# A change to a kernel

A Trainium2 kernel in raw Bass. Each change is traced through the code before it is run; then its result is given, and at the end why.

## The inputs

From the reference program:

~~~python
kernel_name = 'mk_flamingo_gated_d1_seqx_r4_95a286'
~~~

The reference program's inputs, by name, type and shape:

~~~text
x: float32 [8, 512, 256]
ctx_1024: float32 [8, 512, 256]
g_xattn: float32 [1]
g_ffn: float32 [1]
L0_xattn_Wq: float32 [256, 256]
L0_xattn_bq: float32 [256]
L0_xattn_Wk: float32 [256, 256]
L0_xattn_bk: float32 [256]
L0_xattn_Wv: float32 [256, 256]
L0_xattn_bv: float32 [256]
L0_xattn_Wo: float32 [256, 256]
L0_xattn_bo: float32 [256]
L0_ffn_clip_x: float32 [1]
L0_ffn_clip_down: float32 [1]
L0_ffn_w_gate: float32 [704, 256]
L0_ffn_w_up: float32 [704, 256]
L0_ffn_w_down: float32 [256, 704]
~~~

## The kernel

This version passes the check below. Parts that the changes do not touch are left out, as marked.

~~~python
from contextlib import ExitStack
import numpy as np
import concourse.bass as bass
from concourse import mybir
F32 = mybir.dt.float32
BF16 = mybir.dt.bfloat16
ALU = mybir.AluOpType
ACT = mybir.ActivationFunctionType
AX = mybir.AxisListType
B, S, D = 8, 512, 256
H, HD = 16, 16
INNER = 704
P = 128
NT = B * S // P
TPB = S // P
KC = D // P
HPU = 4
UPB = H // HPU
NU = B * UPB
TERMS_Q = (0, 0, 0, 1, 1, 2)
TERMS_K = (0, 1, 2, 0, 1, 0)
NTERM = len(TERMS_Q)
ROWS = NTERM * HD
MROWS = 2
EPS = 1e-5
QMAX = 127.0
MAGIC = 12582912.0
SCALE = HD ** -0.5
NI = INNER // P
REST = INNER - NI * P
NIC = NI + 1
NROW = 2 * NIC + KC * NIC * P // D
PAIRS = NT // 8
SLOTS = 2 * NI + 1
DMA = 16
def over_batches(eng, body, count, peel_last):
    body(0)
    with eng.Fori(1, count - 1 if peel_last else count) as b:
        body(b)
    if peel_last:
        body(count - 1)
def wait_if(eng, sem, value):
    if not isinstance(value, int) or value > 0:
        eng.wait_ge(sem, value)
def is_first(b):
    return isinstance(b, int) and b == 0
def beyond_second(b):
    return not isinstance(b, int) or b >= 2
def is_last(b):
    return isinstance(b, int) and b == B - 1
def build(nc, a, scratch, out_dram):
    top = ExitStack()
    with top:
        def sb(stack, name, shape, dt=F32):
            return stack.enter_context(nc.sbuf_tensor(name, shape, dt))
        def ps(stack, name, shape, dt=F32):
            return stack.enter_context(nc.psum_tensor(name, shape, dt))
        def sem(name):
            return top.enter_context(nc.semaphore(name))
        X = sb(top, "X", [P, NT, D])
        V = sb(top, "V", [P, NT, D])
# ... lines 62 to 72 left out
        wf = sb(top, "wf", [P, NROW, D])
# ... lines 74 to 79 left out
        WD = NROW - KC
# ... lines 81 to 85 left out
        LN_CONST = (0.5, 0.25, 1.0 / D, EPS, -0.5)
# ... lines 87 to 92 left out
        LN_STEPS = 9
# ... lines 94 to 114 left out
        def ln_power(eng, k, b):
            eng.wait_ge(ln_step[k], LN_STEPS * (b + 1))
            nc.gpsimd.tensor_tensor(rstd[:, bass.ds(TPB * b, TPB)], ln_tmp[k][7][:], ln_const[:, 4, :], ALU.pow).then_inc(ln_ready[k], 1)
# ... lines 118 to 127 left out
        NLOAD = 2 * NTERM * DMA
        def load_unit(sp, b, g, which=(0, 1)):
            both = ((k6[g], TERMS_K, 2), (q6[g], TERMS_Q, 0))
            for dst, terms, c0 in (both[w] for w in which):
                for t, n in enumerate(terms):
                    src = scratch[n, c0 + g // 2, (g % 2) * 64:(g % 2) * 64 + 64, bass.ds(b * S, S)]
                    sp.dma_start(dst[t * HD:(t + 1) * HD, :, :], src.rearrange("(h d) t -> d h t", d=HD)).then_inc(unit_in[g], DMA)
# ... lines 135 to 186 left out
        NSTORE = 3 * DMA
        def lag(b, i, n):
            return TPB * b + (i - n)
        def tiles(eng, step, lags):
            def body(b):
                for i in range(TPB):
                    step(TPB * b + i, i, False)
            over_batches(eng, body, B, False)
            for i in range(lags):
                step(NT + i, i, True)
        def behind(T, n):
            return not isinstance(T, int) or T >= n
        CONSTS = 6
# ... lines 200 to 204 left out
                def store(b, hf):
                    wait_if(sp, lo_ready, TPB * b + 2 * hf + 2)
                    for n in range(3):
                        sp.dma_start(scr_v[n, :, :, bass.ds(b * S + hf * 2 * P, 2 * P)], parts[hf][n][:]).then_inc(stored[hf], DMA)
                def body(b, unit=None):
                    for hf in range(2):
                        if not is_first(b):
                            sp.wait_ge(v_ready, TPB * (b - 1) + 2 * hf + 2)
                            sp.dma_start(ctx[hf][:], ctx_v[:, :, bass.ds(b * S + hf * 2 * P, 2 * P)]).then_inc(ctx_in[hf], DMA)
                            store(b - 1, hf)
                        if unit is not None:
                            load_unit(sp, 0, unit, (hf,))
                x_v = a["x"].rearrange("(t p) d -> p t d", p=P)
                def load_x(i, lo, hi):
                    sp.dma_start(X[:, lo:hi, :], x_v[:, lo:hi, :]).then_inc(x_in[i], DMA)
# ... lines 220 to 287 left out
                def body(b):
                    for i in range(TPB):
                        step(TPB * b + i, b, i, False)
# ... lines 291 to 318 left out
                def body(b):
                    for i in range(TPB):
                        step(TPB * b + i, b, i, 0)
# ... lines 322 to 358 left out
                def statistics(b, i):
                    for t in (2 * i, 2 * i + 1):
                        nc.vector.bn_stats(stats[:, bass.ds(TPB * b + t, 1), :].rearrange("p o s -> p (o s)"),
                                           X[:, bass.ds(TPB * b + t, 1), :].rearrange("p o d -> p (o d)")).then_inc(stats_ready[0], 1)
# ... lines 363 to 417 left out
                def step(T, i, tail):
                    if behind(T, 1) and tail < 2:
                        q = (i - 1) % 2
                        pool.wait_ge(rot_ready, T)
                        if behind(T, 3):
                            pool.wait_ge(qkT_ready, T - 2)
                        nc.gpsimd.tensor_tensor(qk[q][:], rc[q][:], rs[q][:], ALU.add).then_inc(roped, 1)
                    if behind(T, 2):
                        j = (i - 2) % TPB
                        pool.wait_ge(mid_ready, T - 1)
                        nc.gpsimd.tensor_tensor(parts[j // 2][2][:, :, (j % 2) * P:(j % 2 + 1) * P], r1[i % 2][:],
                                                parts[j // 2][1][:, :, (j % 2) * P:(j % 2 + 1) * P], ALU.subtract).then_inc(lo_ready, 1)
                def body(b):
                    for i in range(TPB):
                        step(TPB * b + i, i, 0)
                        if i == 2 and not is_last(b):
                            ln_power(pool, 0, b + 1)
# ... lines 435 to 502 left out
        def bank(i):
            return i % 3 if i < 15 else 1
        def wait_bank_read(eng, read, u, i):
            n = 16 * u + i
            back = {0: 4, 1: 2, 2: 4, 15: 2}.get(i, 3)
            if not isinstance(n, int) or n >= back:
                eng.wait_ge(read, n - back + 1)
        NWT = 5
        mx_bf = [m[:].bitcast(BF16).rearrange("p (n q) -> p n q", q=P) for m in mx_ps]
        tail_ps = [mx_ps[1][:], mx_ps[2][:]]
        def is_tail(b):
            return isinstance(b, int) and b == B
        with nc.Block() as block:
            @block.sync
            def _(sp):
                def max_rows(n, g):
                    sp.wait_ge(mrow_ready, n + 1)
                    for i in range(MROWS):
                        sp.dma_start(q6[g][ROWS + i:ROWS + i + 1, :, :].rearrange("o h (t p) -> o (h t) p", p=P),
                                     mrow[g % 2][i * HPU * TPB:(i + 1) * HPU * TPB, :]).then_inc(mrow_in[g], DMA)
                def body(b):
                    for g in range(UPB):
                        u = UPB * b + g
                        nb, ng = (b + 1, g - 1) if g else (b, 3)
                        if not (is_last(b) and g):
                            if not (is_first(b) and g == 0):
                                sp.wait_ge(st_ready, 16 * u)
                            load_unit(sp, nb, ng)
                        if not (is_last(b) and g == 3):
                            max_rows(u + 1, (g + 1) % UPB)
# ... lines 533 to 539 left out
                def max_taken(b, g):
                    pe.wait_ge(mrow_ready, UPB * b + g + 2)
                def scores(b, g, kt, h):
                    u, i = UPB * b + g, HPU * kt + h
                    wait_bank_read(pe, exp_done, u, i)
                    nc.tensor.matmul(st_ps[bank(i)][:], k6[g][:, h, kt * P:(kt + 1) * P], q6[g][:, h, :], start=True, stop=True).then_inc(st_ready, 1)
                def query_scores(b, g, h, qt):
                    i = TPB * h + qt
                    wait_bank_read(pe, mx_read, UPB * b + g, i)
                    nc.tensor.matmul(mx_ps[bank(i)][:], q6[g][0:ROWS, h, qt * P:(qt + 1) * P], k6[g][0:ROWS, h, :],
                                     start=True, stop=True).then_inc(mx_ready, 1)
                def weigh(b, g, kt):
                    u = UPB * b + g
                    pe.wait_ge(exp_done, 16 * u + HPU * (kt + 1))
                    if kt == 0:
                        pe.wait_ge(v_unit, u + 1)
                        if not (is_first(b) and g == 0):
                            pe.wait_ge(oT_ready, u)
                    for h in range(HPU):
                        last = nc.tensor.matmul(pv_ps[32 * h:32 * h + 32, :], v_u[g % 2][:, kt, h, :], prob[kt % 2][:, h, :],
                                                start=(kt == 0), stop=(kt == TPB - 1))
                    last.then_inc(pv_done, 1)
                def max_transpose(b, g):
                    u = UPB * b + g
                    pe.wait_ge(msplit_ready, u + 2)
                    if is_first(b) and g < 2:
                        wait_if(pe, mrow_ready, u + 1)
                    else:
                        pe.wait_ge(attn_ready, u - 1)
                    nc.tensor.transpose(misc_ps[0:2 * HPU * TPB, 0:P // 2].bitcast(BF16),
                                        msplit[(g + 1) % 2][:].rearrange("p n c -> p (n c)"), identb[:]).then_inc(maxT_ready, 1)
                jobs = [wfq[:, w * NIC + i, c * P:(c + 1) * P] for w in range(2) for c in range(KC) for i in range(NIC)]
                jobs += [wdq[:, c, i * P:(i + 1) * P] for i in range(NIC) for c in range(KC)]
                def weight_transpose(n):
                    pe.wait_ge(w_int, 1)
                    pe.wait_ge(mx_read, 16 * NU)
                    wait_if(pe, wT_kept, n - 1)
                    for i, src in enumerate(jobs[8 * n:8 * n + 8]):
                        last = nc.tensor.transpose(mx_bf[n % 2][:, i, :], src, identb[:])
                    last.then_inc(wT_ready, 1)
                def down_scales():
                    pe.wait_ge(diag_ready, KC)
                    pe.wait_ge(wT_kept, 4)
                    for c in range(KC):
                        last = nc.tensor.matmul(mx_ps[1][:, c * P:(c + 1) * P], onesf[:], diag[:, c, :], start=True, stop=True, skip_group_check=True)
                    last.then_inc(ds_ready, 1)
# ... lines 586 to 682 left out
                def exps(b, g, kt, hs):
                    s = TPB * (UPB * b + g) + kt
                    for h in hs:
                        act.wait_ge(st_ready, HPU * s + h + 1)
                        if h == 0 and not (is_first(b) and g == 0 and kt < 2):
                            act.wait_ge(pv_done, s - 1)
                        nc.scalar.activation(prob[kt % 2][:, h, :], st_ps[bank(HPU * kt + h)][:], ACT.Exp, scale=SCALE).then_inc(exp_done, 1)
                def take_max(b, g):
                    act.wait_ge(maxT_ready, UPB * b + g + 2)
                    nc.scalar.activation(mrow[(g + 1) % 2][:], misc_ps[0:2 * HPU * TPB, 0:P // 2].bitcast(BF16), ACT.Copy).then_inc(mrow_ready, 1)
                def take_out(b, g):
                    u = UPB * b + g
                    act.wait_ge(pv_done, TPB * u)
                    if not (is_first(b) and g <= 1):
                        act.wait_ge(outT_ready, u - 1)
                    nc.scalar.activation(oT[:], pv_ps[:], ACT.Copy).then_inc(oT_ready, 1)
                def take_attn(b, hf):
                    act.wait_ge(atT_ready, 2 * (b - 1) + hf + 1)
                    src = mx_ps[0] if is_tail(b) and hf else misc_ps
                    nc.scalar.activation(attnT[:, hf].rearrange("p t c q -> p (t c q)"), src[:], ACT.Copy).then_inc(attnT_ready, 1)
                def body(b):
                    for g in range(UPB):
                        for kt in range(TPB):
                            if kt == 1 and not (is_first(b) and g == 0):
                                take_out(b, g)
                            exps(b, g, kt, (0, 1))
                            if kt == 1 and not (is_last(b) and g == 3):
                                take_max(b, g)
                            if kt >= 2 and g == 1 and not is_first(b):
                                take_attn(b, kt - 2)
                            exps(b, g, kt, (2, 3))
                take_max(0, -1)
                over_batches(act, body, B, True)
                take_out(B, 0)
                for hf in range(2):
                    take_attn(B, hf)
            @block.vector
            def _(dve):
                def maxima(b, g, h, qts):
                    for qt in qts:
                        n = 16 * (UPB * b + g) + 4 * h + qt
                        dve.wait_ge(mx_ready, n + 1)
                        nc.vector.tensor_reduce(negm[g % 2][:, h * TPB + qt:h * TPB + qt + 1], mx_ps[bank(TPB * h + qt)][:], op=ALU.max,
                                                axis=AX.X, negate=True).then_inc(mx_read, 1)
                def normalise(b, g):
                    n = UPB * b + g - 1
                    dve.wait_ge(outT_ready, n)
                    src = misc_ps[:].rearrange("p (t h e) -> p t h e", t=TPB, h=HPU)
                    nc.vector.reciprocal(recip[:], src[:, :, :, HD]).then_inc(recip_ready, 1)
                    dve.wait_ge(recip_ready, n)
                    og = (g - 2) % UPB
                    dst = attn[:, :, og * HPU * HD:(og + 1) * HPU * HD].rearrange("p t (h d) -> p t h d", d=HD)
                    nc.vector.tensor_tensor(dst, src[:, :, :, 0:HD], recip[:].unsqueeze(3).broadcast_to([P, TPB, HPU, HD]), ALU.mult)\
                        .then_inc(attn_ready, 1)
                def residual(b, hf):
                    dve.wait_ge(wo_ready, 2 * (b - 1) + hf + 1)
                    dve.wait_ge(xb_ready, b)
                    xt = X[:, bass.ds(TPB * (b - 1) + 2 * hf, 2), :]
                    src = tail_ps[hf] if is_tail(b) else misc_ps[:]
                    nc.vector.tensor_tensor(xt, src.rearrange("p (t d) -> p t d", t=2), xt, ALU.add).then_inc(x1_ready, 1)
                def x1_statistics(b, hf):
                    dve.wait_ge(x1_ready, 2 * (b - 1) + hf + 1)
                    for t in range(2):
                        T = TPB * (b - 1) + 2 * hf + t
                        nc.vector.bn_stats(stats[:, bass.ds(T, 1), :].rearrange("p o s -> p (o s)"),
                                           X[:, bass.ds(T, 1), :].rearrange("p o d -> p (o d)")).then_inc(stats_ready[1], 1)
                def x1_normalise(b):
                    dve.wait_ge(ln_ready[1], b + 1)
                    for t in range(TPB):
                        T = TPB * b + t
                        nc.vector.tensor_scalar(V[:, bass.ds(T, 1), :].rearrange("p o d -> p (o d)"), X[:, bass.ds(T, 1), :].rearrange("p o d -> p (o d)"),
                                                mean[:, bass.ds(T, 1)], rstd[:, bass.ds(T, 1)], ALU.subtract, ALU.mult).then_inc(xn_done, 1)
                def x1_largest(b):
                    dve.wait_ge(xn_done, TPB * (b + 1))
                    nc.vector.tensor_reduce(xmax[:, bass.ds(b, 1)], V[:, bass.ds(TPB * b, TPB), :], op=ALU.max, axis=AX.XY, apply_absolute_value=True)
                def body(b):
                    for g in range(UPB):
                        mb, mg = (b, g + 2) if g < 2 else (b + 1, g - 2)
                        ahead = not (is_last(b) and g >= 2)
                        for kt in range(TPB):
                            if ahead:
                                maxima(mb, mg, kt, (0, 1))
                            if kt == 0 and not (is_first(b) and g < 2):
                                normalise(b, g)
                            if kt == 2 and g >= 2 and not is_first(b):
                                residual(b, g - 2)
                            if ahead:
                                maxima(mb, mg, kt, (2, 3))
                            if kt == 3 and g >= 2 and not is_first(b):
                                x1_statistics(b, g - 2)
                            if g == 1 and kt == 2 and beyond_second(b):
                                x1_largest(b - 2)
                            if is_last(b) and g >= 2 and 4 * (g - 2) + kt < NWT:
                                keep_weights(4 * (g - 2) + kt)
                            if is_last(b) and g == 3 and kt == 1:
                                dve.wait_ge(ds_ready, 1)
                                nc.vector.tensor_scalar(dscale[:], mx_ps[1][:, 0:D], tanhg[:, 1:2], None, ALU.mult).then_inc(ds_read, 1)
                pieces = [(wgT[:].rearrange("p c (i q) -> p (c i) q", q=P), 0, 12), (wuT[:].rearrange("p c (i q) -> p (c i) q", q=P), 12, 24),
                          (wdT[:].rearrange("p i (c q) -> p (i c) q", q=P), 24, 36)]
                def keep_weights(n):
                    dve.wait_ge(wT_ready, n + 1)
                    for dst, lo, hi in pieces:
                        s0, s1 = max(lo, 8 * n), min(hi, 8 * n + 8)
                        if s0 < s1:
                            last = nc.vector.tensor_copy(dst[:, s0 - lo:s1 - lo, :], mx_bf[n % 2][:, s0 - 8 * n:s1 - 8 * n, :])
                    last.then_inc(wT_kept, 1)
                for c in range(KC):
                    nc.vector.tensor_scalar(bv_rep[:, c, :], onesf[:], bv_col[:, c:c + 1], None, ALU.mult).then_inc(bv_ready, 1)
                nc.vector.tensor_scalar(woT[:], wo_raw[:], tanhg[:, 0:1], None, ALU.mult).then_inc(bv_ready, 1)
                for h in range(HPU):
                    maxima(0, 0, h, range(TPB))
                dve.wait_ge(wobv_ready, 1)
                nc.vector.tensor_tensor(bo_b[:], misc_ps[:, 0:D], bo_raw[:], ALU.add).then_inc(bo_ready, 1)
                for h in range(HPU):
                    maxima(0, 1, h, range(TPB))
                dve.wait_ge(bo_ready, 1)
                nc.vector.tensor_scalar(bo_b[:], bo_b[:], tanhg[:, 0:1], None, ALU.mult).then_inc(bo_ready, 1)
                for c in range(KC):
                    nc.vector.tensor_scalar(diag[:, c, :], ident[:], wscale[:, WD + c:WD + c + 1], None, ALU.mult).then_inc(diag_ready, 1)
                body(0)
                body(1)
                with dve.Fori(2, B - 1) as b:
                    body(b)
                body(B - 1)
                normalise(B, 0)
                normalise(B, 1)
                x1_normalise(B - 2)
                x1_largest(B - 2)
                for hf in range(2):
                    residual(B, hf)
                    x1_statistics(B, hf)
                x1_normalise(B - 1)
                x1_largest(B - 1)
            @block.gpsimd
            def _(pool):
                for i in range(2):
                    nc.gpsimd.memset(v_u[i][:, :, :, HD:32], 0.0).then_inc(v_blank, 1)
                pool.wait_ge(v_blank, 2)
                for i in range(2):
                    nc.gpsimd.memset(v_u[i][:, :, :, HD:HD + 1], 1.0).then_inc(v_blank, 1)
                def split_max(b, g):
                    u = UPB * b + g
                    pool.wait_ge(mx_read, 16 * u + 16)
                    if not (is_first(b) and g < 2):
                        pool.wait_ge(maxT_ready, u - 1)
                    nc.gpsimd.tensor_tensor(msplit[g % 2][:, 0, :], negm[g % 2][:], onesf[:, 0:HPU * TPB], ALU.mult).then_inc(msplit_step, 1)
                    pool.wait_ge(msplit_step, u + 1)
                    nc.gpsimd.tensor_tensor(msplit[g % 2][:, 1, :], negm[g % 2][:], msplit[g % 2][:, 0, :], ALU.subtract).then_inc(msplit_ready, 1)
                def unit_values(b, g):
                    u = UPB * b + g
                    if not (is_first(b) and g < 2):
                        pool.wait_ge(pv_done, TPB * (u - 1))
                    src = V[:, bass.ds(TPB * b, TPB), g * HPU * HD:(g + 1) * HPU * HD].rearrange("p t (h d) -> p t h d", d=HD)
                    nc.gpsimd.tensor_copy(v_u[g % 2][:, :, :, 0:HD], src).then_inc(v_unit, 1)
                def body(b):
                    for g in range(UPB):
                        if not (is_last(b) and g == 3):
                            nb, ng = (b, g + 1) if g < 3 else (b + 1, 0)
                            split_max(nb, ng)
                            unit_values(nb, ng)
                        if g == 0 and beyond_second(b):
                            ln_moments(nc.gpsimd, pool, 1, b - 2)
                            ln_power(pool, 1, b - 2)
                            x1_normalise(b - 2)
                        if g == 2:
                            for t in range(TPB):
                                xt = X[:, bass.ds(TPB * b + t, 1), :].rearrange("p o d -> p (o d)")
                                last = nc.gpsimd.tensor_tensor(xt, xt, bo_b[:], ALU.add)
                            last.then_inc(xb_ready, 1)
                def x1_normalise(b):
                    pool.wait_ge(ln_ready[1], b + 1)
                    tiles = bass.ds(TPB * b, TPB)
                    m, s = (v[:, tiles].unsqueeze(2).broadcast_to([P, TPB, D]) for v in (mean, rstd))
                    nc.gpsimd.tensor_tensor(V[:, tiles, :], X[:, tiles, :], m, ALU.subtract).then_inc(xn_step, 1)
                    pool.wait_ge(xn_step, b + 1)
                    nc.gpsimd.tensor_tensor(V[:, tiles, :], V[:, tiles, :], s, ALU.mult).then_inc(xn_done, TPB)
                pool.wait_ge(v_blank, 4)
                unit_values(0, 0)
                split_max(0, 0)
                for i in range(2 * NIC):
                    nc.gpsimd.tensor_scalar(wf[:, i, :], wf[:, i, :], winv[:, i:i + 1], MAGIC, ALU.mult, ALU.add)
                for c in range(KC):
                    last = nc.gpsimd.tensor_scalar(wd[:, c, :], wd[:, c, :], winv[:, WD + c:WD + c + 1], MAGIC, ALU.mult, ALU.add)
                last.then_inc(w_step, 1)
                pool.wait_ge(w_step, KC + 2)
                nc.gpsimd.tensor_scalar(wfq[:], wf[:], -MAGIC, 1.0, ALU.add, ALU.mult).then_inc(w_int, 1)
                pool.wait_ge(bo_ready, 2)
                body(0)
                body(1)
                with pool.Fori(2, B - 1) as b:
                    body(b)
                body(B - 1)
                for b in (B - 2, B - 1):
                    ln_moments(nc.gpsimd, pool, 1, b)
                    ln_power(pool, 1, b)
        psB.close()
        stB.close()
        mid.close()
        hmax = sb(top, "hmax", [P, PAIRS * SLOTS])
        amax = sb(top, "amax", [P, 2])
        gmax = sb(top, "gmax", [P, 2])
        ascale = sb(top, "ascale", [P, 2])
        ainv = sb(top, "ainv", [P, 2])
        gscale = sb(top, "gscale", [P, 2 * NIC])
        hst = sb(top, "hst", [P, PAIRS * SLOTS, 512])
        stD = ExitStack()
        wf_flat = wf[:].rearrange("p r n -> p (r n)")
        sil = [wf_flat[:, 512 * i:512 * (i + 1)] for i in range(3)]
        upb = [wf_flat[:, 512 * (3 + i):512 * (4 + i)] for i in range(2)]
        xq = [sb(stD, f"xq{i}", [P, 4, D], BF16) for i in range(2)]
        xqT = [sb(stD, f"xqT{i}", [P, KC, 512], BF16) for i in range(2)]
        psD = ExitStack()
        g_ps = [ps(psD, f"g_ps{i}", [P, 512]) for i in range(3)]
        u_ps = [ps(psD, f"u_ps{i}", [P, 512]) for i in range(3)]
        xqT_ps = ps(psD, "xqT_ps", [P, KC, 512], BF16)
        amax_ready = sem("amax_ready")
        gmax_ready = sem("gmax_ready")
        ascale_step = sem("ascale_step")
        ascale_ready = sem("ascale_ready")
        xs_ready = sem("xs_ready")
        xr_ready = sem("xr_ready")
        xq_ready = sem("xq_ready")
        xqT_ready = sem("xqT_ready")
        xqT_kept = sem("xqT_kept")
        gu_ready = sem("gu_ready")
        sil_ready = sem("sil_ready")
        upb_ready = sem("upb_ready")
        hv_ready = sem("hv_ready")
        hg_ready = sem("hg_ready")
        hmax_ready = sem("hmax_ready")
        SLOT = [(0, c) for c in range(NI)] + [(None, NI)] + [(1, c) for c in range(NI)]
        BY_POOL = (1, 4, 7, 9)
        NPOOL = len(BY_POOL)
        NDVE = SLOTS - NPOOL
        def before(p, s, n):
            return (p, s - n) if s >= n else (p - 1, s - n + SLOTS)
        def ring_user(p, s):
            return before(p, s, 3 if s >= SLOTS % 3 else 2)
        def wait_product(eng, p, s):
            if s in BY_POOL:
                eng.wait_ge(hg_ready, NPOOL * p + BY_POOL.index(s) + 1)
            else:
                eng.wait_ge(hv_ready, NDVE * p + sum(t not in BY_POOL for t in range(s + 1)))
        def no_slot(p):
            return isinstance(p, int) and p < 0
        def over_pairs(eng, body, peel_last=False):
            body(0)
            with eng.Fori(1, PAIRS - 1 if peel_last else PAIRS) as p:
                body(p)
            if peel_last:
                body(PAIRS - 1)
        def last_pair(p):
            return isinstance(p, int) and p == PAIRS - 1
        with nc.Block() as block:
            @block.tensor
            def _(pe):
                def transpose_chunk(p, k):
                    n = 2 * p + k
                    pe.wait_ge(xq_ready, n + 1)
                    wait_if(pe, xqT_kept, n)
                    for kc in range(KC):
                        for t in range(4):
                            last = nc.tensor.transpose(xqT_ps[:, kc, t * P:(t + 1) * P], xq[k][:, t, kc * P:(kc + 1) * P], identb[:])
                    last.then_inc(xqT_ready, 1)
                def body(p):
                    for s, (ck, c) in enumerate(SLOT):
                        if s == 0:
                            pe.wait_ge(xqT_kept, 2 * p + 1)
                        if s == NI:
                            pe.wait_ge(xqT_kept, 2 * p + 2)
                        up, us = ring_user(p, s)
                        if not no_slot(up):
                            pe.wait_ge(sil_ready, SLOTS * up + us + 1)
                            if us in BY_POOL:
                                pe.wait_ge(upb_ready, NPOOL * up + BY_POOL.index(us) + 1)
                            else:
                                wait_product(pe, up, us)
                        r = s % 3
                        for dst, w in ((g_ps[r], wgT), (u_ps[r], wuT)):
                            if ck is None:
                                for k in range(2):
                                    lo = NI * P + k * REST
                                    for kc in range(KC):
                                        last = nc.tensor.matmul(dst[k * REST:(k + 1) * REST, :], w[:, kc, lo:lo + REST], xqT[k][:, kc, :],
                                                                start=(kc == 0), stop=(kc == KC - 1))
                            else:
                                for kc in range(KC):
                                    last = nc.tensor.matmul(dst[:], w[:, kc, c * P:(c + 1) * P], xqT[ck][:, kc, :],
                                                            start=(kc == 0), stop=(kc == KC - 1))
                        last.then_inc(gu_ready, 1)
                        if s == 1:
                            transpose_chunk(p, 1)
                        if s == 7 and not last_pair(p):
                            transpose_chunk(p + 1, 0)
                transpose_chunk(0, 0)
                over_pairs(pe, body, True)
            @block.scalar
            def _(act):
                def scale_chunk(p, k):
                    x = V[:, bass.ds(8 * p + 4 * k, 4), :]
                    nc.scalar.activation(x, x, ACT.Copy, bias=MAGIC, scale=ainv[:, 0:1]).then_inc(xs_ready, 1)
                def keep_chunk(p, k):
                    act.wait_ge(xqT_ready, 2 * p + k + 1)
                    nc.scalar.activation(xqT[k][:], xqT_ps[:], ACT.Copy).then_inc(xqT_kept, 1)
                def body(p):
                    for s, (ck, c) in enumerate(SLOT):
                        act.wait_ge(gu_ready, SLOTS * p + s + 1)
                        up, us = ring_user(p, s)
                        if not no_slot(up):
                            wait_product(act, up, us)
                        nc.scalar.activation(sil[s % 3], g_ps[s % 3][:], ACT.Silu, scale=gscale[:, c:c + 1]).then_inc(sil_ready, 1)
                        if s in BY_POOL:
                            j = BY_POOL.index(s)
                            if not (isinstance(p, int) and p == 0 and j < 2):
                                act.wait_ge(hg_ready, NPOOL * p + j - 1)
                            nc.scalar.activation(upb[j % 2], u_ps[s % 3][:], ACT.Copy, scale=gscale[:, NIC + c:NIC + c + 1]).then_inc(upb_ready, 1)
                        if s == 1:
                            keep_chunk(p, 1)
                        if not last_pair(p):
                            if s == 0:
                                scale_chunk(p + 1, 0)
                            if s == 6:
                                scale_chunk(p + 1, 1)
                            if s == 7:
                                keep_chunk(p + 1, 0)
                act.wait_ge(ascale_ready, 1)
                for k in range(2):
                    scale_chunk(0, k)
                keep_chunk(0, 0)
                over_pairs(act, body, True)
            @block.vector
            def _(dve):
                def clip_above(p, k):
                    n = 2 * p + k
                    dve.wait_ge(xs_ready, n + 1)
                    if not (isinstance(p, int) and p == 0):
                        dve.wait_ge(xqT_ready, n - 1)
                    nc.vector.tensor_scalar(xq[k][:], V[:, bass.ds(8 * p + 4 * k, 4), :], MAGIC, QMAX, ALU.subtract, ALU.min)\
                        .then_inc(xr_ready, 1)
                def clip_below(p, k):
                    dve.wait_ge(xr_ready, 2 * p + k + 1)
                    nc.vector.tensor_scalar(xq[k][:], xq[k][:], -QMAX - 1.0, None, ALU.max).then_inc(xq_ready, 1)
                def largest(p, s):
                    n = SLOTS * p + s
                    wait_product(dve, p, s)
                    nc.vector.tensor_reduce(hmax[:, bass.ds(n, 1)], hst[:, bass.ds(n, 1), :].rearrange("p o t -> p (o t)"), op=ALU.max,
                                            axis=AX.X, apply_absolute_value=True).then_inc(hmax_ready, 1)
                PREPARE = ((2, clip_above, 0), (3, clip_below, 0), (8, clip_above, 1), (9, clip_below, 1))
                def body(p):
                    for s, (ck, c) in enumerate(SLOT):
                        if s not in BY_POOL:
                            n = SLOTS * p + s
                            dve.wait_ge(sil_ready, n + 1)
                            nc.vector.scalar_tensor_tensor(hst[:, bass.ds(n, 1), :].rearrange("p o t -> p (o t)"), u_ps[s % 3][:],
                                                           gscale[:, NIC + c:NIC + c + 1], sil[s % 3], ALU.mult, ALU.mult).then_inc(hv_ready, 1)
                        if not last_pair(p):
                            for at, clip, k in PREPARE:
                                if s == at:
                                    clip(p + 1, k)
                        bp, bs = before(p, s, 3)
                        if not no_slot(bp):
                            largest(bp, bs)
                nc.vector.tensor_reduce(amax[:, 0:1], xmax[:], op=ALU.max, axis=AX.X).then_inc(amax_ready, 1)
                dve.wait_ge(gmax_ready, 1)
                nc.vector.tensor_scalar(ascale[:, 0:1], gmax[:, 0:1], clips[:, 0:1], None, ALU.mult).then_inc(ascale_step, 1)
                dve.wait_ge(ascale_step, 1)
                nc.vector.tensor_scalar(gscale[:], wscale[:, 0:2 * NIC], ascale[:, 0:1], None, ALU.mult)
                nc.vector.reciprocal(ainv[:, 0:1], ascale[:, 0:1]).then_inc(ascale_ready, 1)
                for k in range(2):
                    clip_above(0, k)
                    clip_below(0, k)
                over_pairs(dve, body, True)
                for s in range(SLOTS - 3, SLOTS):
                    largest(PAIRS - 1, s)
                dve.wait_ge(hmax_ready, PAIRS * SLOTS)
                nc.vector.tensor_reduce(amax[:, 1:2], hmax[:], op=ALU.max, axis=AX.X).then_inc(amax_ready, 1)
            @block.gpsimd
            def _(pool):
                def body(p):
                    for s in range(SLOTS):
                        if s in BY_POOL:
                            j = BY_POOL.index(s)
                            pool.wait_ge(upb_ready, NPOOL * p + j + 1)
                            nc.gpsimd.tensor_tensor(hst[:, bass.ds(SLOTS * p + s, 1), :].rearrange("p o t -> p (o t)"), upb[j % 2], sil[s % 3],
                                                    ALU.mult).then_inc(hg_ready, 1)
                pool.wait_ge(amax_ready, 1)
                nc.gpsimd.partition_all_reduce(gmax[:, 0:1], amax[:, 0:1], P, bass.bass_isa.ReduceOp.max).then_inc(gmax_ready, 1)
                over_pairs(pool, body, True)
                pool.wait_ge(amax_ready, 2)
                nc.gpsimd.partition_all_reduce(gmax[:, 1:2], amax[:, 1:2], P, bass.bass_isa.ReduceOp.max)
        psD.close()
        stD.close()
        stE = ExitStack()
        v_flat = V[:].rearrange("p t d -> p (t d)")
        hq_even = sb(stE, "hq_even", [P, SLOTS, 512], BF16)
        hq = [hq_even[:], v_flat[:, 2048:2048 + SLOTS * 256].bitcast(BF16).rearrange("p (s n) -> p s n", n=512)]
        y1 = [v_flat[:, 512 * i:512 * (i + 1)].rearrange("p (t d) -> p t d", t=2) for i in range(2)]
        y2 = [v_flat[:, 512 * (2 + i):512 * (3 + i)].rearrange("p (t d) -> p t d", t=2) for i in range(2)]
        psE = ExitStack()
        y_ps = [ps(psE, f"y_ps{i}", [P, 2, D]) for i in range(4)]
        e_step = sem("e_step")
        e_scaled = sem("e_scaled")
        hs_ready = sem("hs_ready")
        hr_ready = sem("hr_ready")
        hq_ready = sem("hq_ready")
        GROUPS = [(s, min(s + 2, SLOTS)) for s in range(0, SLOTS, 2)]
        NG = len(GROUPS)
        def group_of(s):
            return next(j for j, (lo, hi) in enumerate(GROUPS) if s < hi)
        y_ready = sem("y_ready")
        y1_ready = sem("y1_ready")
        y2_ready = sem("y2_ready")
        out_done = [sem(f"out_done{i}") for i in range(2)]
        def over_pairs_2(eng, body):
            body(0, 0)
            body(1, 1)
            with eng.Fori(1, PAIRS // 2) as pp:
                for odd in range(2):
                    body(2 * pp + odd, odd)
        with nc.Block() as block:
            @block.vector
            def _(dve):
                nc.vector.tensor_scalar(ascale[:, 1:2], gmax[:, 1:2], clips[:, 1:2], None, ALU.mult).then_inc(e_step, 1)
                dve.wait_ge(e_step, 1)
                nc.vector.reciprocal(ainv[:, 1:2], ascale[:, 1:2]).then_inc(e_scaled, 1)
                nc.vector.tensor_scalar(dscale[:], dscale[:], ascale[:, 1:2], None, ALU.mult).then_inc(e_step, 1)
                dve.wait_ge(e_step, 2)
                def scale_out(p, m):
                    n = 4 * p + m
                    dve.wait_ge(y_ready, n + 1)
                    if not (isinstance(p, int) and p == 0 and m < 2):
                        dve.wait_ge(y2_ready, n - 1)
                    nc.vector.tensor_tensor(y1[m % 2], y_ps[m][:], dscale[:].unsqueeze(1).broadcast_to([P, 2, D]), ALU.mult).then_inc(y1_ready, 1)
                def clip_above(p, odd, j):
                    lo, hi = GROUPS[j]
                    dve.wait_ge(hs_ready, NG * p + j + 1)
                    if not (isinstance(p, int) and p < 2):
                        dve.wait_ge(y_ready, 4 * (p - 2) + (2 if hi <= NI else 4))
                    nc.vector.tensor_scalar(hq[odd][:, lo:hi, :], hst[:, bass.ds(SLOTS * p + lo, hi - lo), :], MAGIC, QMAX, ALU.subtract, ALU.min)\
                        .then_inc(hr_ready, 1)
                def clip_below(p, odd, j):
                    lo, hi = GROUPS[j]
                    dve.wait_ge(hr_ready, NG * p + j + 1)
                    nc.vector.tensor_scalar(hq[odd][:, lo:hi, :], hq[odd][:, lo:hi, :], -QMAX - 1.0, None, ALU.max).then_inc(hq_ready, 1)
                def body(p, odd):
                    first = isinstance(p, int) and p == 0
                    for j in range(NG):
                        clip_above(p, odd, j)
                        if j:
                            clip_below(p, odd, j - 1)
                        if not first and j < 2:
                            scale_out(p - 1, 2 + j)
                        if j >= NG - 2:
                            scale_out(p, j - (NG - 2))
                    clip_below(p, odd, NG - 1)
# ... lines 1138 to 1141 left out
            def _(act):
                def body(p):
                    for lo, hi in GROUPS:
                        h = hst[:, bass.ds(SLOTS * p + lo, hi - lo), :]
                        nc.scalar.activation(h, h, ACT.Copy, bias=MAGIC, scale=ainv[:, 1:2]).then_inc(hs_ready, 1)
                act.wait_ge(e_scaled, 1)
                over_pairs(act, body)
# ... lines 1149 to 1173 left out
                def add_residual(p, m):
                    n = 4 * p + m
                    pool.wait_ge(y1_ready, n + 1)
                    if not (isinstance(p, int) and p == 0 and m < 2):
                        pool.wait_ge(out_done[m % 2], DMA * (2 * p + m // 2))
                    nc.gpsimd.tensor_tensor(y2[m % 2], y1[m % 2], X[:, bass.ds(8 * p + 2 * m, 2), :], ALU.add).then_inc(y2_ready, 1)
                def body(p):
                    if not (isinstance(p, int) and p == 0):
                        for m in (2, 3):
                            add_residual(p - 1, m)
                    for m in (0, 1):
                        add_residual(p, m)
# ... lines 1186 to 1189 left out
            def _(sp):
                out_v = out_dram.rearrange("(t p) d -> p t d", p=P)
                def body(p):
                    for m in range(4):
                        sp.wait_ge(y2_ready, 4 * p + m + 1)
                        sp.dma_start(out_v[:, bass.ds(8 * p + 2 * m, 2), :], y2[m % 2]).then_inc(out_done[m % 2], DMA)
                over_pairs(sp, body)
                for i in range(2):
                    sp.wait_ge(out_done[i], 2 * PAIRS * DMA)
        psE.close()
        stE.close()
def rope_table():
    inv = (np.float32(1.0) / np.power(np.float32(10000.0), np.arange(0, HD, 2, dtype=np.float32) / np.float32(HD))).astype(np.float32)
    freq = np.arange(S, dtype=np.float32)[:, None] * inv[None, :]
    emb = np.concatenate([freq, freq], axis=-1)
    sign = np.concatenate([-np.ones(HD // 2), np.ones(HD // 2)]).astype(np.float32)
    return np.concatenate([np.cos(emb), np.sin(emb) * sign], axis=-1).astype(np.float32)
def kernel(x, ctx_1024, g_xattn, g_ffn, L0_xattn_Wq, L0_xattn_bq, L0_xattn_Wk, L0_xattn_bk, L0_xattn_Wv, L0_xattn_bv,
# ... lines 1208 to 1220 left out
    for name, value in flat.items():
        value = np.ascontiguousarray(value)
        arrays[f"in_{name}"] = value
        aps[name] = nc.dram_tensor(f"in_{name}", value.shape, mybir.dt.from_np(value.dtype), kind="ExternalInput").ap()
    scratch = nc.dram_tensor("qk_parts", (3, 4, P, B * S), BF16, kind="Internal").ap()
    out = nc.dram_tensor("out", (B * S, D), F32, kind="ExternalOutput").ap()
# ... lines 1227 to 1230 left out
~~~

## The check

Each version is built for the chip and then run in the instruction-level simulator with its race detector on. The run must end, and the outputs must be finite and agree with the reference within bounds. A version can fail by a data race, a semaphore race, a deadlock, NaN or inf, wrong values, a read of memory that it has not written, or a refusal by the build. The simulator fills memory that was never written with NaN and refuses most reads of bytes that still belong to an earlier tile.

## Change 1, to the kernel above

~~~diff
--- before.py
+++ after.py
@@ -911,7 +911,7 @@
         hg_ready = sem("hg_ready")
         hmax_ready = sem("hmax_ready")
         SLOT = [(0, c) for c in range(NI)] + [(None, NI)] + [(1, c) for c in range(NI)]
-        BY_POOL = (1, 4, 7, 9)
+        BY_POOL = (1, 3, 5, 7, 9)
         NPOOL = len(BY_POOL)
         NDVE = SLOTS - NPOOL
         def before(p, s, n):
~~~

### Trace

1. The diff has one hunk: `BY_POOL = (1, 4, 7, 9)` becomes `(1, 3, 5, 7, 9)`.
   - NPOOL goes from 4 to 5 and NDVE from 7 to 6.
   - Slots 3 and 5 move from DVE to ACT plus Pool, and slot 4 moves back to DVE.
   - Touched: `upb[0..1]`, `sil`, `u_ps`, `hst`, and the semaphores `hg_ready`, `hv_ready` and `upb_ready`. No tensor changes shape.

2. Constants: INNER = 704 gives NI = 5, REST = 64, NIC = 6, SLOTS = 11 and PAIRS = 4. Per pair the DVE slots are 0, 2, 4, 6, 8, 10 (six increments of `hv_ready`) and the Pool slots are five increments of `hg_ready`. `wait_product` derives both targets from the tuple. Slot 10 of pair p waits `hv_ready` >= 6p + 6, and slot 9 waits `hg_ready` >= 5p + 5. The counts agree.

3. Does `upb[j % 2]` still alternate when NPOOL is odd? Pair 0 uses buffers 0, 1, 0, 1, 0 and pair 1 starts with 0 again. So products n = 4 (p=0, s=9) and n = 5 (p=1, s=1) share `upb[0]`. The explicit guard `act.wait_ge(hg_ready, NPOOL * p + j - 1)` asks for only 4 at p=1, j=0. That covers products 0 to 3 and leaves product 4 possibly still reading. This guard alone does not order the overwrite.

4. Do other ACT waits cover that gap? At p=1, s=0, ACT calls `ring_user(1, 0)`. Since SLOTS % 3 = 2 and s < 2, this is `before(1, 0, 2)` = (0, 9). Slot 9 is in BY_POOL, so `wait_product` waits `hg_ready` >= 5, which is product 4 finished. ACT issues this wait one slot before it writes `upb[0]` at s=1. For general p the value is 5(p-1) + 5 = 5p, including in the Fori trips and the peeled p=3. The gap is closed by the `wait_product(act, up, us)` call at s=0.

5. The other `upb` reuses in pair 1:
   - j=1 writes buffer 1, last read by n=3; the wait is 5.
   - j=2 rewrites what n=5 read; the wait is 6.
   - j=3 follows n=6 with wait 7, and j=4 follows n=7 with wait 8.
   - In pair 0, j < 2 needs no wait, and j=2, 3, 4 wait 1, 2, 3.

   Each covers the previous reader.

6. The `sil`, `g_ps` and `u_ps` rings have three entries. Slot 0 follows slot 9 and slot 1 follows slot 10, as `ring_user` returns. Slot 2 returns (p-1, 10), yet index 2 was last used by slot 8. Does that still cover it? Slots 8 and 10 are both DVE in the new tuple, so `hv_ready` >= 6p includes slot 8's product, which read `sil[2]` and `u_ps[2]`. `sil_ready` for slot 10 includes slot 8's Silu, the reader of `g_ps[2]`, because ACT is strict FIFO per the Trainium skill's PSUM page. From slot 3 on, the ring is exactly three back. Where that user is a Pool slot, PE waits `upb_ready`, the ACT read of `u_ps`, and ACT waits `hg_ready`, the Pool read of `sil`.

7. Is slot 5, the split slot `(None, NI)`, legal on Pool? PE fills both 64-partition halves of `u_ps[2]` before `gu_ready`. ACT scales by `gscale[:, NIC + 5]`, the column the DVE form used. Pool then reads only SBUF `upb` and `sil` and writes `hst`; the PSUM read stays on ACT. The arithmetic is still (u·scale)·sil in fp32.

8. Does any wait cycle appear?
   - DVE now skips a product at s=3 and s=5, but the clip and `largest` code sits outside that `if`, so `clip_below(p+1, 0)` at s=3 still runs.
   - PE at s=7 needs slot 4's `hv_ready`, which DVE gives after s=3. Its transpose then needs `xq_ready` 2p+3 from that same s=3 clip.
   - ACT's `keep_chunk(p+1, 0)` at s=7 follows that transpose.
   - DVE at s=8 needs `xs_ready` from ACT's s=6, which waits on Pool's slot 3, already fed.
   - `largest` at s=4, 6, 8, 10 waits on Pool slots 1, 3, 5, 7, and slot 9 is taken at s=1 of the next pair. On DVE's side each of those depends only on earlier work.
   - In the last pair the tail handles slots 8 to 10 with `hv_ready` 23 and 24 and `hg_ready` 20, which are the totals produced.

   No cycle.

9. Pool's reads: it waits `upb_ready` 5p + j + 1. ACT issued the matching Silu before that copy, so `sil` is written. Every `hst` product is waited on by `largest` before the block's final reduction, and the printed stage E code uses SLOTS, not BY_POOL.

10. Weighing: the riskiest access is ACT's write to `upb[0]` at s=1 of pairs 1 to 3, where the parity guard is one product short. ACT's slot 0 ring wait on (p-1, 9) closes it. No fault remains in the printed code, so the forecast is a pass.

Verdict before the run: it passes the check (chance of passing: 93 in 100).

### Result

The version passed the check.

## Why change 1 passed

A near version failed with a data race:

~~~text
RaceCondition: Single-core race (core 0)
WRITE(wf) without proper synchronization with prior op READ(wf) which is Pool instruction #339, but this WRITE is only synchronized with Pool instructions through #338.
Prior Instruction I-5829 :  PL TensorTensor wait:S[upb_ready]>=4 out=[dt.float32@hst_set+4096:[[22528, 128], [1, 512]]] in=[dt.float32@wf_set+2048:[[4608, 128], [1, 512]], dt.float32@wf_set+1024:[[4608, 128], [1, 512]]] op=AluOpType.mult  update:S[hg_ready]++1
[cut]
~~~

From that version to this one:

~~~diff
--- before.py
+++ after.py
@@ -912,5 +912,5 @@
         hmax_ready = sem("hmax_ready")
         SLOT = [(0, c) for c in range(NI)] + [(None, NI)] + [(1, c) for c in range(NI)]
-        BY_POOL = (1, 3, 6, 8)
+        BY_POOL = (1, 3, 5, 7, 9)
         NPOOL = len(BY_POOL)
         NDVE = SLOTS - NPOOL
~~~

The easiest break is slot 2. `ring_user(p, s)` returns `before(p, s, 3 if s >= SLOTS % 3 else 2)`. With SLOTS 11, s = 2 takes 3 and names slot 10 of the pair before. But `sil[2]` was last used by slot 8 (8 % 3 = 2). The wait names the wrong slot and is safe only if slot 8's product is covered by slot 10's or by an earlier wait of ACT.

In the new tuple both slots are DVE work, so `hv_ready` >= 6p covers slot 8. The earlier `(1, 4, 7, 9)` had both on DVE too.

The near tuple `(1, 3, 6, 8)` put slot 8 on Pool and left 9 and 10 on DVE. Its message shows a Pool read with `upb_ready` >= 4, `hst` offset 4096 (slot 8), `wf` offsets 2048 and 1024 (`upb[1]`, `sil[2]`): pair 0's slot 8. ACT's last Pool wait was `hg_ready` >= 3, at pair 1's slot 1 (4·1 + 0 - 1), matching "only synchronized with Pool instructions through #338". The message does not name the write. By the code, ACT next rewrites `upb[1]` at pair 1's slot 3, after `hg_ready` >= 4, which leaves the `sil[2]` Silu at pair 1's slot 2.

Now slot 9 is Pool work, so slot 0 also waits `hg_ready` >= 5p. That additionally covers `upb[0]`, where the guard gives only 5p - 1. The rule comes from the code, and the message confirms it.

On a chip. No chip run of this version is shown, and a pass in the simulator leaves that open.

The trace in hindsight. The forecast was right. Step 6 decided it: it saw that slot 2's ring wait names slot 10 while index 2 was last used by slot 8, and closed that by both being DVE. Steps 3 and 4 correctly close a second risk: the parity guard gives 4 at pair 1's first Pool slot, and the slot 0 wait gives 5. The recounts hold: 6p and 5p, and tail values 23, 24 and 20. Step 10 ranks `upb[0]` as riskiest; the near run failed on slot 2's ring instead, which step 6 had covered. The pass agrees with steps 4 and 8 in the simulator. No step rests on left-out lines.

To carry over. When slots move between engines in a ring whose length does not divide the slot count, check at each wrap that the wait covers the slot that last used that index, on the engine that now serves it. With an odd count of moved slots, recheck the parity guard of any two-buffer exchange across pairs.
